# A change to a kernel

A Trainium2 kernel in raw Bass. Each change is traced through the code before it is run; then its result is given, and at the end why.

## The inputs

From the reference program:

~~~python
kernel_name = 'mk_conv_preact_d2_conv_nhwc768_r4_5d087d'
~~~

The reference program's inputs, by name, type and shape:

~~~text
x: float32 [16, 32, 32, 192]
L0_conv_w_qkv: float32 [576, 192]
L0_conv_b_qkv: float32 [576]
L0_conv_w_proj: float32 [192, 192]
L0_conv_b_proj: float32 [192]
L0_conv_rel_pos_h: float32 [63, 16]
L0_conv_rel_pos_w: float32 [63, 16]
L1_conv_registers: float32 [16, 192]
L1_conv_qkv_w: float32 [576, 192]
L1_conv_qkv_b: float32 [576]
L1_conv_out_w: float32 [192, 192]
L1_conv_out_b: float32 [192]
~~~

## The kernel

This version passes the check below. Parts that the changes do not touch are left out, as marked.

~~~python
import concourse.bass as bass
from concourse import mybir
from contextlib import ExitStack
B, H, W, C = 16, 32, 32, 192
S = H * W
NH, D = 12, 16
G, GH = 3, 4
TT = S // 128
CH = C // 2
REG = 16
KW = S + 32
WIN = 7
# ... lines 13 to 28 stand in the diff
    return isinstance(image, int) and image == n
def start_row(q):
    return min(max(q - WIN // 2, 0), H - WIN)
def key_rows(qt):
    return start_row(4 * qt), start_row(4 * qt + 3) + WIN
def query_rows(kt):
    seen = [q for q in range(H) if start_row(q) <= 4 * kt + 3 and start_row(q) + WIN > 4 * kt]
    return seen[0], seen[-1] + 1
def max_jobs(layer, image, g):
    return [("max", layer, image, g, n) for n in range(ITEMS[layer] + 1)]
def rel_jobs(image, g):
    return [("rel", 0, image, g, n) for n in range(RELS)]
def stat_jobs(layer, image):
    return [("stat", layer, image, 0, n) for n in range(2)]
def among(jobs, few, at, step):
    out, before = [], 0
    for n, job in enumerate(few):
        here = int(len(jobs) * (at + n * step))
        out += jobs[before:here] + [job]
# ... lines 48 to 64 stand in the diff
            after += [[at + k for k in ks] for ks in spread(part, steps, 0 if g else SKIP[layer])]
            at += len(part)
    for g in range(G):
# ... lines 68 to 76 stand in the diff
    if i0 is not None:
        last = sum(first, [])
# ... lines 79 to 85 stand in the diff
    if n0 is not None:
        yield "prep", 0, n0, None, none
    if i0 is not None:
        yield "stats", 1, i0, None, none
    if i1 is not None:
        yield from mains(1, i1, coming) if i0 is not None else mains(1, i1, *first[1:], [])
        yield "out", 1, i1, None, none
# ... lines 93 to 99 stand in the diff
    yield "jobs", 0, 0, None, (coming, [list(range(len(coming)))])
    yield from block_stages(0, None, 1)
def after_loop():
    yield from block_stages(B - 1, B - 2, None)
    yield from block_stages(None, B - 1, None)
def attention_kernel(nc, x, wqkv0, bqkv0, wo0, bo0, relh, relw, regs, wqkv1, bqkv1, wo1, bo1, out):
    F32, F16 = mybir.dt.float32, mybir.dt.float16
# ... lines 107 to 110 left out
    ctx = ExitStack()
    with ctx:
        def sb(name, shape, dt=F32):
            return ctx.enter_context(nc.sbuf_tensor(name, shape, dt))
        def sem(name):
# ... lines 116 to 122 stand in the diff
        vreg = sb("vreg", [128, G, 128])
        probs = sb("probs", [128, RING, GH, 512])
        onorm = probs[:, 0, 0:3, :].rearrange("p a n -> p (a n)").rearrange("p (t c) -> p t c", t=TT)
# ... lines 126 to 132 stand in the diff
        LO = flat[:, G * S // 2:G * S].bitcast(F16).rearrange("p (g n) -> p g n", g=G)
        WT = [sb(f"WT{n}", [CH + 1, 2, 3 * C]) for n in range(2)]
# ... lines 135 to 141 stand in the diff
        st = sb("st", [CH, 2, 2])
        gs = sb("gs", [CH, 2, 2])
        nrm = sb("nrm", [CH, 4, 2])
        epsc = sb("epsc", [CH, 2])
        negh = sb("negh", [CH, 2])
        scratch = sb("scratch", [CH, 5])
        negone = sb("negone", [CH, 2])
        mx = sb("mx", [128, GH * TT, 2])
# ... lines 150 to 168 stand in the diff
        xin_in, xres_in = sem("xin_in"), sem("xres_in")
        pool_steps = sems("pool_steps")
        stat_done = sems("stat_done")
        stat_used = sems("stat_used")
        nb_done = sems("nb_done")
        xT_done = sems("xT_done")
        xn_act, xn_dve = sems("xn_act"), sems("xn_dve")
        qk_done = sems("qk_done")
        hi_done, lo_done = sems("hi_done"), sems("lo_done")
        v_done = sems("v_done")
# ... lines 179 to 184 stand in the diff
        mrow_in = [[sem(f"mrow_in{g}_l{n}") for g in range(G)] for n in range(2)]
        st_done = sems("st_done")
        p_done = sems("p_done")
        pv_done = sems("pv_done")
# ... lines 189 to 192 left out
        ob_done = sems("ob_done")
        obc_done = sems("obc_done")
        y_done = sems("y_done")
        res_done = sems("res_done")
# ... lines 197 to 207 stand in the diff
        consts_done = sem("consts_done")
        rows_done = sem("rows_done")
        rows_in = sem("rows_in")
        tr_done = sem("tr_done")
        wt_done = sem("wt_done")
        kb_done = sem("kb_done")
        tab_done = sem("tab_done")
        tabhi_done = sem("tabhi_done")
# ... lines 216 to 220 left out
        pool_chain = sem("pool_chain")
# ... lines 222 to 232 left out
        def consumed(job):
            kind, layer, image, group, n = job
            if kind == "rel":
                return rello_done, (image * G + group) * RELS + n + 1
            if kind == "stat":
                return stat_used[layer], image * 2 + n + 1
# ... lines 239 to 252 stand in the diff
                if take_wait:
                    take_wait((hi_done, lo_done).index(ready) + (0 if groups == 1 else 2))
            for k, (lo, hi) in enumerate(((0, 1), (1, G))):
                for n, (dst, r, src) in enumerate(copies):
                    if n == 0:
                        wait(hi_done, hi)
                    elif src is LO and copies[n - 1][2] is HI:
                        wait(lo_done, hi)
                    for j in range(GH):
                        row = part * GC + D * j
                        queue.dma_start(dst[r:r + D, GH * lo + j:GH * hi:GH, 0:S],
                                        src[row:row + D, lo:hi, :]).then_inc(done[k], 16)
        @block.sync
        def _(sp):
            sp.dma_start(xin[:], x_t[0]).then_inc(xin_in, 16)
            for n in range(2):
                if n:
                    sp.wait_ge(tr_done, 24)
                sp.dma_start(wnat, WQKV[n].rearrange("(m p) c -> p m c", p=GC)).then_inc(w_in[n], 16)
                sp.dma_start(wonat, WO[n].rearrange("(m p) c -> p m c", p=GC)).then_inc(w_in[n], 16)
                bias = BQKV[n].rearrange("(a n) -> a n", a=1)
                for k in range(2):
                    sp.dma_start(qk_cols(WT[n][CH:CH + 1, 1, :], k),
                                 bias[:, k * C:(k + 1) * C].rearrange("a (g c) -> a g c", g=G)).then_inc(w_in[n], 16)
                sp.dma_start(WT[n][CH:CH + 1, 1, 2 * C:3 * C], bias[:, 2 * C:3 * C]).then_inc(w_in[n], 16)
# ... lines 278 to 293 stand in the diff
                    sp.dma_start(A1[r:r + 32, :, :],
                                 mask[:, n:n + 1, :].broadcast_to((32, NH, S))).then_inc(rows_in, 16)
                for h in range(NH):
                    sp.dma_start(K1[112:113, h, :], ones).then_inc(rows_in if h < NH - 1 else out_in, 16)
                sp.wait_ge(regkv_done, 1)
# ... lines 299 to 313 stand in the diff
                        sp.dma_start(A[layer][r:r + 1, GH * group:GH * group + GH, :],
                                     mrow[layer][:, group, :]).then_inc(mrow_in[layer][group], 16)
                if kind == "main" and L == 0 and g == 0 and not is_image(im, B - 1):
                    sp.wait_ge(xT_done[0], im * 4 + 4)
                    sp.dma_start(xin[:], x_t[im + 1]).then_inc(xin_in, 16)
                if kind == "main" and L == 0 and g == 1:
                    if not is_image(im, 0):
                        sp.wait_ge(xT_done[1], im * 4)
# ... lines 322 to 329 left out
        def _(pool):
            step = [0]
            def chained(ins):
                step[0] += 1
                ins.then_inc(pool_chain, 1)
                pool.wait_ge(pool_chain, step[0])
# ... lines 336 to 339 left out
            chained(nc.gpsimd.affine_select(out=ident[:], in_=ident[:], compare_op=ALU.not_equal, fill=1.0,
                                            base=0, pattern=[[-1, 128]], channel_multiplier=1))
            chained(nc.gpsimd.memset(flip, 0.0))
            chained(nc.gpsimd.affine_select(out=flip, in_=flip, compare_op=ALU.not_equal, fill=1.0,
                                            base=-62, pattern=[[1, 63]], channel_multiplier=1))
            chained(nc.gpsimd.memset(gmat[:], 1.0 / (CG * S)))
            gv = gmat[:].rearrange("p (a b) -> p a b", b=CG)
            chained(nc.gpsimd.affine_select(out=gv, in_=gv, compare_op=ALU.is_ge, fill=0.0, base=0,
                                            pattern=[[-CG, CH // CG], [0, CG]], channel_multiplier=1))
# ... lines 349 to 357 stand in the diff
            pool.wait_ge(consts_done, 1)
            def static_rows():
                for n, v in ((0, 1.0), (1, 1.0), (2, BIG), (3, BIG)):
                    chained(nc.gpsimd.memset(oneh[:, n, :], v))
                    o = oneh[:, n, :].rearrange("p (a b) -> p a b", b=W)
# ... lines 363 to 365 left out
                R = WIN // 2
                for n in range(2):
                    chained(nc.gpsimd.memset(mask[:, n, :], 0.0))
                    m = mask[:, n, :].rearrange("p (a b) -> p a b", b=W)
                    def select(lo, hi, base, step_q, cm):
                        sub = m[:, lo:hi, :] if n == 0 else m[:, :, lo:hi]
                        pat = [[step_q, hi - lo], [0, W]] if n == 0 else [[0, H], [step_q, hi - lo]]
                        chained(nc.gpsimd.affine_select(out=sub, in_=sub, compare_op=ALU.is_ge, fill=-BIG,
                                                        base=base, pattern=pat, channel_multiplier=cm))
# ... lines 375 to 382 left out
            def statistics(L, im):
# ... lines 384 to 415 left out
                tt(nrm[:, 3, :], nrm[:, 3, :], negone[:], ALU.mult).then_inc(nb_done[L], 1)
                assert step[0] == POOL_STEPS
            def stage(kind, L, im, g, jobs):
                if kind == "stats":
                    statistics(L, im)
# ... lines 421 to 427 stand in the diff
                    pool.wait_ge(res_done[0], im * 4 + 4)
                    pool.wait_ge(out_in, im * 16 + 16)
                    take_wait()
                    nc.gpsimd.tensor_copy(x1[:], xres[:]).then_inc(x1_copied, 1)
            run_stages(pool, stage)
        @block.scalar
        def _(act):
            def copy(out_, in_, scale=1.0):
                return nc.scalar.activation(out_, in_, ACT.Copy, scale=scale)
            for n in range(2):
                act.wait_ge(w_in[n], 16 * 6)
                kb = qk_cols(WT[n][CH:CH + 1, 1, :], 1)
                copy(kb, kb, D ** -0.5).then_inc(kb_done, 1)
                for t in range(24):
                    m, c = t // 2, t % 2
                    act.wait_ge(tr_done, 24 * n + t + 1)
                    if m < 6:
                        dst = qk_cols(WT[n][0:CH, c, :], m // G)[:, m % G, :]
                    elif m < 9:
                        dst = WT[n][0:CH, c, m * GC:(m + 1) * GC]
# ... lines 448 to 454 stand in the diff
                    for k in range(2):
                        act.wait_ge(q_in[pl][k], (pi + 1) * PER_Q[pl])
                        act.wait_ge(k_in[pl][k], (pi + 1) * PER_K[pl])
            def stage(kind, L, im, g, jobs):
                if kind == "prep":
                    act.wait_ge(nb_done[L], im + 1)
                    for half in range(2):
                        act.wait_ge(xT_done[L], im * 4 + 2 * half + 1)
                        nc.scalar.activation(xn[0:CH, 0, 512 * half:512 * half + 512], P[0:CH, half, :], ACT.Identity,
                                             bias=nrm[:, 3, 0:1], scale=nrm[:, 2, 0:1]).then_inc(xn_act[L], 1)
                    for m, b in enumerate((6, 4, 0)):
                        act.wait_ge(qk_done[L], im * G + m + 1)
                        copy(HI[:, m, :], banks(b, 2)).then_inc(hi_done[L], 1)
                    for n, b in enumerate((2, 3, 6, 7)):
                        act.wait_ge(v_done[L], im * 4 + n + 1)
                        copy(V[L][:, 2 * n:2 * n + 2, :, 0:D],
                             P[:, b, 0:2 * C].rearrange("p (t h d) -> p t h d", t=2, h=NH)).then_inc(vc_done[L], 1)
                    prepared.append((L, im))
                if kind == "jobs":
# ... lines 474 to 508 stand in the diff
                copy(oraw[:, g, half * 512:(half + 1) * 512], P[:, 6 + half, :]).then_inc(o_done[L], 1)
            run_stages(act, stage)
        @block.vector
        def _(dve):
            V_ = nc.vector
            V_.memset(xn[CH:CH + 1, :, :], 1.0)
            V_.memset(P[:, 6:8, :], 0.0)
            V_.memset(K0[96:97, :, :], 1.0)
            V_.memset(K1[0:64, :, S:KW], 0.0)
# ... lines 518 to 534 stand in the diff
            dve.wait_ge(reghi_done, 1)
            V_.tensor_tensor(rlo, P[0:GC, 0:G, 0:32], rhi, ALU.subtract)
            for j in range(GH):
                r = slice(32 * j, 32 * j + 32)
                last = V_.tensor_copy(vreg[r, :, 32 * j:32 * j + D],
                                      P[r, 3, 0:C].rearrange("p (g c) -> p g c", g=G)[:, :, D * j:D * j + D])
            last.then_inc(regkv_done, 1)
            def stage(kind, L, im, g, jobs):
                if kind == "prep":
                    dve.wait_ge(nb_done[L], im + 1)
                    for half in range(2):
                        dve.wait_ge(xT_done[L], im * 4 + 2 * half + 2)
                        V_.tensor_scalar(xn[0:CH, 1, 512 * half:512 * half + 512], P[0:CH, 2 + half, :],
                                         nrm[:, 2, 1:2], nrm[:, 3, 1:2], ALU.mult, ALU.add).then_inc(xn_dve[L], 1)
                    for m, b in enumerate((6, 4, 0)):
                        dve.wait_ge(hi_done[L], im * G + m + 1)
                        V_.tensor_tensor(LO[:, m, :], banks(b, 2), HI[:, m, :],
                                         ALU.subtract).then_inc(lo_done[L], 1)
                for at in sum(jobs[1], []):
                    job = jobs[0][at]
# ... lines 555 to 564 stand in the diff
                        V_.tensor_copy((st, gs)[n][:].rearrange("p a b -> p (a b)"),
                                       P[0:CH, job_bank(at), 0:4]).then_inc(used, 1)
                        continue
                    dve.wait_ge(smax_done[layer], value)
                    bank = P[:, job_bank(at), :]
                    if n == ITEMS[layer]:
                        V_.tensor_scalar(mrow[layer][:, group, :], bank[0:GH * TT, 0:128], -1.0, None,
                                         ALU.mult).then_inc(used, 1)
# ... lines 573 to 577 left out
                    else:
                        lo, hi = key_rows(n % TT)
# ... lines 580 to 603 left out
        def _(pe):
            mm = nc.tensor.matmul
# ... lines 606 to 609 left out
            for n in range(2):
                pe.wait_ge(w_in[n], 16 * 6)
                for t in range(24):
                    m, c = t // 2, t % 2
                    if 24 * n + t >= 4:
                        pe.wait_ge(wt_done, 24 * n + t - 3)
                    src = wnat[:, m, :] if m < 9 else wonat[:, m - 9, :]
# ... lines 617 to 625 stand in the diff
            pe.wait_ge(kb_done, 2)
            pe.wait_ge(regT_done, 1)
            for g in range(G):
                chunks(P[0:GC, g, 0:32], lambda k, s: qk_cols(WT[1][0:k, s, :], 1)[:, g, :],
                       lambda k, s: regT[0:k, s, 0:32])
            chunks(P[:, 3, 0:C], lambda k, s: regT[0:k, s, :],
                   lambda k, s: WT[1][0:k, s, 2 * C:3 * C]).then_inc(reg_done, 1)
            pe.wait_ge(regkv_done, 1)
            def project(L, im):
                src = xin if L == 0 else xres
# ... lines 636 to 676 left out
            def run_job(jobs, at):
                what, layer, image, group, n = jobs[0][at]
                if at >= JOBS:
                    pe.wait_ge(*consumed(jobs[0][at - JOBS]))
                if what == "stat":
                    bank = P[0:CH, job_bank(at), :]
                    if n == 0:
                        pe.wait_ge(pool_steps[layer], image * POOL_STEPS + SUM_STEPS)
                        for c in range(2):
                            for k in range(2):
                                last = mm(bank[:, 2 * c + k:2 * c + k + 1], xsum[:, k, c * CH:(c + 1) * CH],
                                          onecol[:], start=True, stop=True)
                    else:
                        pe.wait_ge(*consumed(jobs[0][at][:4] + (0,)))
# ... lines 691 to 717 stand in the diff
                    else:
                        pe.wait_ge(*consumed(jobs[0][at - 1]))
                    last = nc.tensor.transpose(bank[0:GH * TT, 0:128], mxc[:], ident[:])
                elif layer == 0:
                    h, qt, half = GH * group + n // (2 * TT), n // 2 % TT, n % 2
                    last = mm(bank, A0[0:ROWS_MAX[0], h, 128 * qt:128 * qt + 128],
                              K0[0:ROWS_MAX[0], h, half * 512:(half + 1) * 512], start=True, stop=True)
                else:
                    h, qt = GH * group + n // TT, n % TT
                    lo, hi = key_rows(qt)
                    cols = W * (hi - lo)
                    lhs = A1[0:ROWS_MAX[1], h, 128 * qt:128 * qt + 128]
                    mm(bank[:, 0:cols], lhs, K1[0:ROWS_MAX[1], h, W * lo:W * hi], start=True, stop=True)
                    last = mm(bank[:, cols:cols + REG], lhs, K1[0:ROWS_MAX[1], h, S:S + REG], start=True, stop=True)
                last.then_inc(smax_done[layer], 1)
            def jobs_read(jobs):
# ... lines 734 to 744 stand in the diff
                    pe.wait_ge(p_done[L], base + ends[u])
                    slot = (g * UNITS[L] + u) % RING
                    if g == 0 and u == 0:
                        banks_read(2)
                    if g and u % (TT, UNITS[1])[L] == 0:
                        pe.wait_ge(o_done[L], im * 6 + 2 * g - (0 if L or u else 1))
                    if L == 0:
                        half, kt = u // TT, u % TT
                        for j in range(GH):
                            last = mm(P[32 * j:32 * j + D + 1, 6 + half, :], V[0][:, kt, GH * g + j, :],
                                      probs[:, slot, j, :], start=(kt == 0), stop=(kt == TT - 1))
                    elif u == 0:
                        for half in range(2):
                            last = mm(P[:, 6 + half, :], vreg[:, g, :], probs[:, slot, half, :],
                                      start=True, stop=False, skip_group_check=True)
                    else:
                        kt = u - 1
                        lo, hi = (W * r for r in query_rows(kt))
                        for half in range(2):
                            a, b = max(lo, 512 * half), min(hi, 512 * half + 512)
                            for j in range(GH if a < b else 0):
                                last = mm(P[32 * j:32 * j + D + 1, 6 + half, a - 512 * half:b - 512 * half],
                                          V[1][:, kt, GH * g + j, :], probs[:, slot, j, a - lo:b - lo],
# ... lines 768 to 776 stand in the diff
                        if L == 0:
# ... lines 778 to 800 stand in the diff
                if g == G - 1:
                    jobs_read(jobs)
            def deliver(L, im):
                for t in range(TT):
                    if t % 4 == 0:
                        pe.wait_ge(o_done[L], im * 6 + 5 + t // 4)
                    for g in range(G):
                        last = nc.tensor.transpose(P[:, t, 128 * g:128 * g + 128],
                                                   oraw[:, g, 128 * t:128 * t + 128], ident[:])
                    last.then_inc(ot_done[L], 1)
                for q in range(2):
                    pe.wait_ge(on_done[L], im * 2 + q + 1)
                    for t in range(4 * q, 4 * q + 4):
                        for c in range(2):
                            last = nc.tensor.transpose(P[0:CH, 2 * q + c, 128 * (t % 4):128 * (t % 4) + 128],
# ... lines 816 to 845 left out
def kernel(**inputs):
# ... lines 847 to 852 left out
    for name in _INS:
        a = _np.ascontiguousarray(inputs[name])
        arrays[f"in_{name}_dram"] = a
        args.append(nc.dram_tensor(f"in_{name}_dram", a.shape, _mybir.dt.from_np(a.dtype), kind="ExternalInput").ap())
# ... lines 857 to 860 left out
~~~

## The check

Each version is built for the chip and then run in the instruction-level simulator with its race detector on. The run must end, and the outputs must be finite and agree with the reference within bounds. A version can fail by a data race, a semaphore race, a deadlock, NaN or inf, wrong values, a read of memory that it has not written, or a refusal by the build. The simulator fills memory that was never written with NaN and refuses most reads of bytes that still belong to an earlier tile. The race detector takes semaphore waits and drains, with what follows from them, as order. Queue order serves between TensorE's matmuls and transposes, except in the row-tile case below; on another engine it does not order a compute instruction's write after an earlier compute instruction's read, whatever the distance. It also counts as data races, when nothing orders them, two engines on one PSUM bank and 32-partition quadrant, reads included; two matmuls from different row tiles of one tiling mode into one bank and quadrant; and two Pool instructions in which different Q7 cores both read or both write the same 16 partitions, the cores being counted from each operand's start partition. A wait on an engine's compute instruction covers its earlier compute instructions. Most reads of SBUF or PSUM bytes last written under another tensor's name are refused, padding included.

## Change 1, to the kernel above

~~~diff
--- before.py
+++ after.py
@@ -13,16 +13,19 @@
 EPS = 1e-5
 BIG = 60000.0
 ROWS_MAX = (96, 112)
-ROWS_LO = 96
+ROWS = 113
 GC = GH * D
 CG = C // 32
-RELS = H // 4
+RELS = 4
+QB = S // 4
+FIRST_REL, FIRST_MAX = (12, 44, 70), 32
 UNITS = (16, 9)
 STEPS = (64, 34)
+EVICTIONS = (32, 34)
 ITEMS = (GH * TT * 2, GH * TT)
 HALF_UNITS = ((TT, 2 * TT), (6, 9))
 SKIP = (6, 0)
-SCORES, JOBS = 3, 3
+SCORES, JOBS = 4, 2
 TAIL = 3
 RING = 2
 def is_image(image, n):
@@ -48,17 +51,34 @@
         before = here
     return out + jobs[before:]
 def work(jobs):
-    return sum({"rel": 12, "stat": 1, "max": (6, 4)[j[1]]}[j[0]] for j in jobs)
+    return sum({"stat": 1, "max": (6, 4)[j[1]]}[j[0]] for j in jobs)
 def spread(jobs, steps, first):
     after, at = [[] for _ in range(steps)], 0
     for k, job in enumerate(jobs):
         after[first + at * (steps - TAIL - first) // work(jobs)].append(k)
         at += work([job])
     return after
+def prepared(image):
+    return sum((rel_jobs(image, g) for g in range(G)), []) + max_jobs(0, image, 0)
+def prepared_at(coming):
+    after, maxes = [[] for _ in range(G * STEPS[1])], [k for k, job in enumerate(coming) if job[0] == "max"]
+    steps = G * STEPS[1] - TAIL - FIRST_MAX
+    places = [0] * len(coming)
+    for at, k in enumerate(maxes):
+        places[k] = FIRST_MAX + at * steps // len(maxes)
+    for k, job in enumerate(coming):
+        if job[0] == "rel":
+            places[k] = FIRST_REL[job[3]] + job[4]
+        if job[0] == "stat":
+            places[k] = G * STEPS[1] * (6 + job[4]) // 10
+    order = sorted(range(len(coming)), key=lambda k: places[k])
+    for k, was in enumerate(order):
+        after[places[was]].append(k)
+    return [coming[was] for was in order], after
 def mains(layer, image, *parts):
     steps, full = STEPS[layer], sum(parts, [])
     if len(parts) == 1:
-        after = spread(full, G * steps, SKIP[layer])
+        full, after = prepared_at(full)
     else:
         after, at = [], 0
         for g, part in enumerate(parts):
@@ -68,9 +88,9 @@
         yield "main", layer, image, g, (full, after[steps * g:steps * (g + 1)])
 def block_stages(i0, i1, n0):
     none = ([], [])
-    coming = rel_jobs(n0, 0) + among(max_jobs(0, n0, 0), rel_jobs(n0, 1), 0.0, 1 / RELS) if n0 is not None else []
+    coming = prepared(n0) if n0 is not None else []
     if i0 is not None:
-        coming = among(coming, stat_jobs(1, i0), 0.6, 0.1)
+        coming = coming + stat_jobs(1, i0)
     first = [max_jobs(1, i1, g) for g in range(G)] if i1 is not None else [[]]
     if i1 is not None:
         yield "prep", 1, i1, None, none
@@ -79,7 +99,7 @@
         if n0 is not None:
             yield "stats", 0, n0, None, none
             last = among(last, stat_jobs(0, n0), 0.4, 0.1)
-        yield from mains(0, i0, among(max_jobs(0, i0, 1), rel_jobs(i0, 2), 0.0, 1 / RELS), max_jobs(0, i0, 2), last)
+        yield from mains(0, i0, max_jobs(0, i0, 1), max_jobs(0, i0, 2), last)
         yield "out", 0, i0, None, none
     else:
         yield "jobs", 1, i1, None, (first[0], [list(range(len(first[0])))])
@@ -93,7 +113,7 @@
     else:
         yield "jobs", 0, n0, None, (coming, [list(range(len(coming)))])
 def before_loop():
-    coming = rel_jobs(0, 0) + max_jobs(0, 0, 0) + rel_jobs(0, 1)
+    coming = prepared(0)
     yield "stats", 0, 0, None, ([], [])
     yield "jobs", 0, 0, None, (stat_jobs(0, 0), [[0, 1]])
     yield "prep", 0, 0, None, ([], [])
@@ -116,7 +136,8 @@
             return ctx.enter_context(nc.semaphore(name))
         def sems(name):
             return [sem(f"{name}_l0"), sem(f"{name}_l1")]
-        A0, B0, K0 = (sb(n, [128, NH, S], F16) for n in ("A0", "B0", "K0"))
+        A0, K0 = (sb(n, [128, NH, S], F16) for n in ("A0", "K0"))
+        B0, E0 = sb("B0", [128, NH // 2, S], F16), sb("E0", [128, S], F16)
         A1, K1 = sb("A1", [128, NH, S], F16), sb("K1", [128, NH, KW], F16)
         A = (A0, A1)
         V = [sb(f"V{n}", [128, TT, NH, D + 1]) for n in range(2)]
@@ -126,7 +147,7 @@
         xin = sb("xin", [128, TT, C])
         xres = sb("xres", [128, TT, C])
         x1 = sb("x1", [128, TT, C])
-        xn = sb("xn", [CH + 1, 2, S])
+        xn = sb("xn", [128, 2, S])
         oraw = sb("oraw", [128, G, S])
         flat = oraw[:].rearrange("p g n -> p (g n)")
         HI = flat[:, 0:G * S // 2].bitcast(F16).rearrange("p (g n) -> p g n", g=G)
@@ -135,7 +156,10 @@
         WOT = [sb(f"WOT{n}", [CH + 1, 2, C]) for n in range(2)]
         ident = sb("ident", [128, 128])
         gmat = sb("gmat", [CH, CH])
-        RT = sb("RT", [32, 2, 64], F16)
+        Z = sb("Z", [128, 2, 2, 64, 4], F16)
+        QA = sb("QA", [128, 2 * GH, QB], F16)
+        rello = sb("rello", [128, 2, GH, QB], F16)
+        relhi = xn[:, 0, :].bitcast(F16).rearrange("p (k h q) -> p k h q", k=2, h=GH)
         xsum = sb("xsum", [128, 2, C])
         xsq = sb("xsq", [128, C])
         onecol = sb("onecol", [128, 1])
@@ -150,19 +174,18 @@
         mxc = sb("mxc", [128, GH * TT])
         mrow = [sb(f"mrow{n}", [GH * TT, G, 128], F16) for n in range(2)]
         rcp = sb("rcp", [128, 2, 4, NH])
-        notlo = sb("notlo", [32, 1])
         wnat = flat[0:GC, 0:9 * C].rearrange("p (m c) -> p m c", m=9)
         wonat = flat[0:GC, 9 * C:12 * C].rearrange("p (m c) -> p m c", m=3)
-        rtab = flat[0:63, 12 * C:12 * C + 64].rearrange("p (k c) -> p k c", k=2)
-        rnat = flat[:, 13 * C:14 * C]
-        flip = flat[0:63, 14 * C:14 * C + 63]
-        ktmp = xn[0:32, 0, 0:64].bitcast(F16)
+        rtab = flat[0:63, 12 * C:12 * C + 256].rearrange("p (k c) -> p k c", k=2)
+        rnat = flat[:, 12 * C + 256:13 * C + 256]
+        flip = flat[0:63, 14 * C + 64:14 * C + 127]
         oneh = probs[0:32, 0, :, :].bitcast(F16).rearrange("p m n -> p (m n)").rearrange("p (m n) -> p m n", m=4)
         mask = probs[0:32, 1, :, :].bitcast(F16).rearrange("p m n -> p (m n)").rearrange("p (m n) -> p m n", m=4)
         ones = x1[0:1, :, :].bitcast(F16).rearrange("p t c -> p (t c)")[:, 0:KW]
         rhi = x1[0:GC, 4, 0:48].bitcast(F16).rearrange("p (g n) -> p g n", g=G)
         regT = x1[0:CH + 1, 6:8, 0:128]
         rlo = x1[0:GC, 5, 0:48].bitcast(F16).rearrange("p (g n) -> p g n", g=G)
+        ktmp = x1[:, 4, 64:128].bitcast(F16).rearrange("p (k n) -> p k n", k=2)
         P = ctx.enter_context(nc.psum_tensor("P", [128, 8, 512], F32))
         def banks(a, n, rows=128):
             return P[0:rows, a:a + n, :].rearrange("p b n -> p (b n)")
@@ -179,6 +202,8 @@
         vc_done = sems("vc_done")
         q_in, k_in = ([[sem(f"{n}_l{m}_set{k}") for k in range(2)] for m in range(2)] for n in ("q_in", "k_in"))
         rel_done, relhi_done, rello_done = sem("rel_done"), sem("relhi_done"), sem("rello_done")
+        qa_in = [sem(f"qa_in_set{k}") for k in range(2)]
+        relhi_in, rello_in = ([sem(f"{n}_in{g}") for g in range(G)] for n in ("relhi", "rello"))
         smax_done = sems("smax_done")
         smax_used = sems("smax_used")
         comb_done = sem("comb_done")
@@ -197,11 +222,12 @@
         x1_copied = sem("x1_copied")
         out_in = sem("out_in")
         PER_ITEMS = [G * (n + 1) for n in ITEMS]
-        PER_STEPS = [G * n for n in STEPS]
+        PER_STEPS = [G * n for n in EVICTIONS]
         PER_UNITS = [G * n for n in UNITS]
-        PER_Q, PER_K = (16 * 16, 12 * 16), (8 * 16, 12 * 16)
+        PER_Q, PER_K = (12 * 16, 12 * 16), (12 * 16, 12 * 16)
         SUM_STEPS, POOL_STEPS = 3 * TT - 2, 3 * TT - 2 + 5
-        ROWS_IN = (6 + NH - 1 + 12) * 16
+        PER_QA, PER_REL = 4 * 16, (8 * 16, 16 * 16)
+        ROWS_IN = (10 + NH - 1 + 12) * 16
         w_in = sems("w_in")
         tab_in = sem("tab_in")
         scratch_zero = sem("scratch_zero")
@@ -239,14 +265,12 @@
             return smax_used[layer], image * PER_ITEMS[layer] + group * (ITEMS[layer] + 1) + n + 1
         def job_bank(at):
             return SCORES + at % JOBS
-        def rel_views(at, g, n, *operands):
-            heads = slice(GH * g, GH * g + GH)
-            rows, cols = (P[r:r + 32, job_bank(at), :].rearrange("p (a h q) -> p a h q", a=4, h=GH) for r in (32, 64))
-            yield (rows.rearrange("p a h q -> p h a q"),
-                   *(t[32:64, heads, 128 * n:128 * n + 128].rearrange("p h (a q) -> p h a q", a=4) for t in operands))
-            yield (cols.rearrange("p a h q -> p h q a"),
-                   *(t[64:96, heads, 0:S].rearrange("p h (q w) -> p h q w", w=W)[:, :, :, 4 * n:4 * n + 4]
-                     for t in operands))
+        def rel_view(at, n, operand):
+            bank, part = P[:, job_bank(at), :], n % 2
+            t = operand[:, n // 2, :, :].rearrange("p h (b w) -> p h b w", w=W)
+            if n // 2 == 0:
+                return bank.rearrange("p (b h w) -> p h b w", b=4, h=GH), t[:, :, 4 * part:4 * part + 4, :]
+            return bank.rearrange("p (w h b) -> p h b w", w=16, h=GH), t[:, :, :, 16 * part:16 * part + 16]
         def rows_to_operands(queue, L, im, part, copies, done, take_wait=None):
             def wait(ready, groups):
                 queue.wait_ge(ready[L], im * G + groups)
@@ -278,16 +302,18 @@
                 sp.dma_start(WOT[n][CH:CH + 1, 1, :], BO[n].rearrange("(a n) -> a n", a=1)).then_inc(w_in[n], 16)
                 if n == 0:
                     for k, t in enumerate((relh, relw)):
-                        for half in range(2):
-                            sp.dma_start(rtab[:, k, half * D:(half + 1) * D], t).then_inc(tab_in, 16)
+                        for copy in range(8):
+                            sp.dma_start(rtab[:, k, copy * D:(copy + 1) * D], t).then_inc(tab_in, 16)
                     sp.wait_ge(scratch_zero, 1)
                     for j in range(GH):
                         sp.dma_start(rnat[32 * j:32 * j + REG, :], regs).then_inc(tab_in, 16)
             def static_rows():
                 sp.wait_ge(rows_done, 1)
-                for r, n in ((32, 0), (64, 1)):
+                for r, n in ((0, 0), (32, 1)):
                     sp.dma_start(K0[r:r + 32, :, :],
                                  oneh[:, n:n + 1, :].broadcast_to((32, NH, S))).then_inc(rows_in, 16)
+                    for tile in range(2):
+                        sp.dma_start(E0[64 * tile + r:64 * tile + r + 32, :], oneh[:, n, :]).then_inc(rows_in, 16)
                 for r, n in ((48, 0), (80, 1)):
                     sp.dma_start(K1[r:r + 32, :, 0:S],
                                  oneh[:, 2 + n:3 + n, :].broadcast_to((32, NH, S))).then_inc(rows_in, 16)
@@ -299,15 +325,43 @@
                 for r, src in ((0, rhi), (16, rlo), (32, rhi)):
                     for j in range(GH):
                         sp.dma_start(K1[r:r + D, j:NH:GH, S:KW], src[D * j:D * j + D, :, :]).then_inc(rows_in, 16)
+            def query_blocks(im, k):
+                sp.wait_ge(q_in[0][k], (im + 1) * PER_Q[0])
+                heads = (slice(0, GH), slice(GH, NH))[k]
+                for a in range(4):
+                    sp.dma_start(QA[32 * a:32 * a + 32, 0:GH * (k + 1), :],
+                                 A0[64:96, heads, QB * a:QB * a + QB]).then_inc(qa_in[k], 16)
+            def rel_rows_hi(group):
+                for table in range(2):
+                    for a in range(4):
+                        sp.dma_start(A0[32 * table:32 * table + 32, GH * group:GH * group + GH, QB * a:QB * a + QB],
+                                     relhi[a:128:4, table, :, :]).then_inc(relhi_in[group], 16)
+            def rel_rows_lo(group):
+                pairs = slice(GH // 2 * group, GH // 2 * group + GH // 2)
+                for table in range(2):
+                    for tile in range(2):
+                        r = 64 * tile + 32 * table
+                        for a in range(4):
+                            sp.dma_start(B0[r:r + 32, pairs, QB * a:QB * a + QB],
+                                         rello[a:128:4, table, tile:GH:2, :]).then_inc(rello_in[group], 16)
             def stage(kind, L, im, g, jobs):
                 if kind == "prep":
-                    rows_to_operands(sp, L, im, 0, (((A0, 0, HI), (A0, 16, HI), (B0, 0, LO), (B0, 16, LO)),
+                    rows_to_operands(sp, L, im, 0, (((A0, 64, HI), (A0, 97, HI), (A0, 80, LO)),
                                                     ((A1, 0, HI), (A1, 16, HI), (A1, 32, LO)))[L], q_in[L])
+                    if L == 0:
+                        query_blocks(im, 0)
                     if L == 0 and is_image(im, 0):
                         static_rows()
                 for at in sum(jobs[1], []):
                     job = jobs[0][at]
                     what, layer, image, group, n = job
+                    if what == "rel" and n == RELS - 1:
+                        sp.wait_ge(relhi_done, consumed(job)[1])
+                        rel_rows_hi(group)
+                        sp.wait_ge(*consumed(job))
+                        if group == 0:
+                            query_blocks(image, 1)
+                        rel_rows_lo(group)
                     if what == "max" and n == ITEMS[layer]:
                         sp.wait_ge(*consumed(job))
                         r = ROWS_MAX[layer]
@@ -349,9 +403,7 @@
             chained(nc.gpsimd.affine_select(out=gv, in_=gv, compare_op=ALU.is_ge, fill=0.0, base=CG - 1,
                                             pattern=[[CG, CH // CG], [0, CG]], channel_multiplier=-1))
             nc.gpsimd.memset(onecol[:], 1.0)
-            nc.gpsimd.memset(negone[:], -1.0)
-            chained(nc.gpsimd.memset(notlo[:], -1.0))
-            chained(nc.gpsimd.memset(notlo[0:D, :], 0.0))
+            chained(nc.gpsimd.memset(negone[:], -1.0))
             chained(nc.gpsimd.memset(regT[CH:CH + 1, :, :], 0.0))
             nc.gpsimd.memset(regT[CH:CH + 1, 1, :].rearrange("p (j r) -> p j r", j=GH)[:, :, 0:REG],
                              1.0).then_inc(consts_done, 1)
@@ -421,7 +473,7 @@
                     if L == 0 and is_image(im, 0):
                         static_rows()
                 if kind == "prep":
-                    rows_to_operands(pool, L, im, 1, (((K0, 0, HI), (K0, 16, LO)),
+                    rows_to_operands(pool, L, im, 1, (((K0, 64, HI), (K0, 80, HI), (K0, 97, LO)),
                                                       ((K1, 0, HI), (K1, 32, HI), (K1, 16, LO)))[L], k_in[L],
                                      take_wait)
                 if kind == "prep" and L == 1:
@@ -448,7 +500,12 @@
                     else:
                         dst = WOT[n][0:CH, c, (m - 9) * GC:(m - 8) * GC]
                     copy(dst, P[0:CH, t % 4, 0:GC], D ** -0.5 if m // G == 1 else 1.0).then_inc(wt_done, 1)
-            prepared = []
+            prepared, related = [], []
+            def rel_moved():
+                while related:
+                    image = related.pop()
+                    act.wait_ge(relhi_in[G - 1], (image + 1) * PER_REL[0])
+                    act.wait_ge(rello_in[G - 1], (image + 1) * PER_REL[1])
             def rows_moved():
                 while prepared:
                     pl, pi = prepared.pop()
@@ -474,35 +531,52 @@
                     for at in sum(jobs[1], []):
                         high_part(jobs[0][at], at)
                     rows_moved()
+                    rel_moved()
                 if kind == "main":
-                    base, ubase = im * PER_STEPS[L] + g * STEPS[L], im * PER_UNITS[L] + g * UNITS[L]
-                    step = 0
+                    base, ubase = im * PER_STEPS[L] + g * EVICTIONS[L], im * PER_UNITS[L] + g * UNITS[L]
+                    step, evicted = 0, 0
                     after = jobs[1]
                     for u in range(UNITS[L]):
                         if u >= RING or g:
                             act.wait_ge(pv_done[L], ubase + u - RING + 1)
-                        for j in range(2 if L and u == 0 else GH):
-                            act.wait_ge(st_done[L], base + step + 1)
-                            n = 512 if L == 0 or u == 0 else W * (query_rows(u - 1)[1] - query_rows(u - 1)[0])
-                            nc.scalar.activation(probs[:, (g * UNITS[L] + u) % RING, j, 0:n],
-                                                 P[:, (g * STEPS[L] + step) % SCORES, 0:n],
-                                                 ACT.Exp).then_inc(p_done[L], 1)
-                            for at in after[step]:
-                                high_part(jobs[0][at], at)
-                            step += 1
+                        slot = (g * UNITS[L] + u) % RING
+                        for j in range(0, 2 if L and u == 0 else GH, 1 if L else 2):
+                            act.wait_ge(st_done[L], base + evicted + 1)
+                            if L == 0:
+                                nc.scalar.activation(probs[:, slot, j:j + 2, :],
+                                                     P[:, 2 * (evicted % 2):2 * (evicted % 2) + 2, :],
+                                                     ACT.Exp).then_inc(p_done[L], 1)
+                            else:
+                                n = 512 if u == 0 else W * (query_rows(u - 1)[1] - query_rows(u - 1)[0])
+                                nc.scalar.activation(probs[:, slot, j, 0:n],
+                                                     P[:, (g * STEPS[L] + step) % SCORES, 0:n],
+                                                     ACT.Exp).then_inc(p_done[L], 1)
+                            evicted += 1
+                            for _ in range(1 if L else 2):
+                                for at in after[step]:
+                                    high_part(jobs[0][at], at)
+                                step += 1
                         if u == HALF_UNITS[L][0] + 1:
                             copy_out(L, im, g, ubase, 0)
                     copy_out(L, im, g, ubase, 1)
                 if kind == "out":
+                    rel_moved()
                     for half in range(2):
                         act.wait_ge(ob_done[L], im * 2 + half + 1)
                         copy(xn[0:CH, :, half * 512:(half + 1) * 512],
                              P[0:CH, 2 * half:2 * half + 2, :]).then_inc(obc_done[L], 1)
             def high_part(job, at):
-                if job[0] == "rel":
+                what, layer, image, group, n = job
+                if what == "rel":
+                    if n == 0 and not (group == 0 and is_image(image, 0)):
+                        before = image if group == 0 else image + 1
+                        act.wait_ge(relhi_in[group - 1], before * PER_REL[0])
+                        act.wait_ge(rello_in[group - 1], before * PER_REL[1])
                     act.wait_ge(rel_done, consumed(job)[1])
-                    for src, dst in rel_views(at, job[3], job[4], A0):
-                        copy(dst, src).then_inc(relhi_done, 1)
+                    src, dst = rel_view(at, n, relhi)
+                    copy(dst, src).then_inc(relhi_done, 1)
+                    if n == RELS - 1 and group == G - 1:
+                        related.append(image)
             def copy_out(L, im, g, ubase, half):
                 rows_moved()
                 act.wait_ge(pv_done[L], ubase + HALF_UNITS[L][half])
@@ -518,17 +592,20 @@
             V_.memset(K1[64:112, :, S:KW], 0.0)
             for n in range(2):
                 V_.memset(V[n][:, :, :, D:D + 1], 1.0)
+            V_.memset(Z[:], 0.0)
             V_.memset(vreg[:], 0.0).then_inc(dve_set, 1)
             dve.wait_ge(dve_set, 1)
             for j in range(GH):
                 V_.memset(vreg[32 * j:32 * j + REG, :, 32 * j + D:32 * j + D + 1], 1.0).then_inc(dve_set, 1)
             dve.wait_ge(tab_done, 1)
             for k in range(2):
-                V_.tensor_copy(ktmp[:, 64 * k:64 * k + 63], P[0:32, 4 + k, 0:63]).then_inc(tabhi_done, 1)
+                V_.tensor_copy(ktmp[:, k, 0:63], P[:, 4 + k, 0:63]).then_inc(tabhi_done, 1)
             dve.wait_ge(tabhi_done, 2)
-            for k in range(2):
-                V_.scalar_tensor_tensor(RT[:, k, 0:63], ktmp[:, 64 * k:64 * k + 63], notlo[:, 0:1],
-                                        P[0:32, 4 + k, 0:63], ALU.mult, ALU.add)
+            for a in range(4):
+                r = slice(32 * a, 32 * a + 32)
+                for k, lo, hi in ((0, 24 - 8 * a, 63 - 8 * a), (1, 0, 63)):
+                    V_.tensor_copy(Z[r, k, 0, 0:hi - lo, a], P[r, 4 + k, lo:hi])
+                    V_.tensor_tensor(Z[r, k, 1, 0:hi - lo, a], P[r, 4 + k, lo:hi], ktmp[r, k, lo:hi], ALU.subtract)
             V_.tensor_copy(regT[0:CH, :, :], P[0:CH, 4:6, 128:256]).then_inc(regT_done, 1)
             dve.wait_ge(reg_done, 1)
             V_.tensor_copy(rhi, P[0:GC, 0:G, 0:32]).then_inc(reghi_done, 1)
@@ -555,10 +632,9 @@
                     what, layer, image, group, n = job
                     used, value = consumed(job)
                     if what == "rel":
-                        for k, (src, low, high) in enumerate(rel_views(at, group, n, B0, A0)):
-                            dve.wait_ge(relhi_done, 2 * value - 1 + k)
-                            last = V_.tensor_tensor(low, src, high, ALU.subtract)
-                        last.then_inc(used, 1)
+                        dve.wait_ge(relhi_done, value)
+                        (src, high), (_, low) = rel_view(at, n, relhi), rel_view(at, n, rello)
+                        V_.tensor_tensor(low, src, high, ALU.subtract).then_inc(used, 1)
                         continue
                     if what == "stat":
                         dve.wait_ge(stat_done[layer], value)
@@ -617,9 +693,9 @@
                     nc.tensor.transpose(P[0:CH, t % 4, 0:GC], src[:, c * CH:(c + 1) * CH],
                                         ident[0:GC, 0:GC]).then_inc(tr_done, 1)
                 if n == 0:
-                    pe.wait_ge(tab_in, 16 * 8)
+                    pe.wait_ge(tab_in, 16 * 20)
                     for k in range(2):
-                        mm(P[0:32, 4 + k, 0:63], rtab[:, k, :], flip, start=True, stop=True)
+                        mm(P[:, 4 + k, 0:63], rtab[:, k, :], flip, start=True, stop=True)
                         last = nc.tensor.transpose(P[0:CH, 4 + k, 128:256], rnat[:, k * CH:(k + 1) * CH], ident[:])
                     last.then_inc(tab_done, 1)
             pe.wait_ge(wt_done, 48)
@@ -691,27 +767,33 @@
                         last = mm(bank[:, 0:4], gmat[:], st[:].rearrange("p a b -> p (a b)"), start=True, stop=True)
                     last.then_inc(stat_done[layer], 1)
                     return
+                bank = P[:, job_bank(at), :]
+                if what == "rel":
+                    if n == 0 and group < 2:
+                        pe.wait_ge(qa_in[group], (image + 1) * PER_QA)
+                    first = GH if group == G - 1 else 0
+                    q = QA[:, first:first + GH, :].rearrange("p h (b w) -> p h b w", w=W)
+                    part, cols = n % 2, 128 if n // 2 == 0 else 32
+                    for b in range(512 // cols):
+                        for s in range(2):
+                            if n // 2 == 0:
+                                hb = 4 * part + b
+                                x, rhs = 7 - hb, q[:, :, hb, :]
+                            else:
+                                w = 16 * part + b
+                                x, rhs = W - 1 - w, q[:, :, :, w]
+                            lhs = Z[:, n // 2, s, x:x + 32, :].rearrange("p x a -> p (x a)")
+                            last = mm(bank[:, cols * b:cols * b + cols], lhs, rhs, start=(s == 0), stop=(s == 1))
+                    last.then_inc(rel_done, 1)
+                    return
                 if n == 0 and group < 2:
                     pe.wait_ge(q_in[layer][group], (image + 1) * PER_Q[layer])
-                    if what == "max":
-                        pe.wait_ge(k_in[layer][group], (image + 1) * PER_K[layer])
-                    if what == "max" and layer == 0 and is_image(image, 0):
+                    pe.wait_ge(k_in[layer][group], (image + 1) * PER_K[layer])
+                    if layer == 0 and is_image(image, 0):
                         pe.wait_ge(rows_in, ROWS_IN)
                         pe.wait_ge(out_in, 16)
-                if what == "rel":
-                    mm(P[0:32, job_bank(at), 0:1], ident[:, 0:32], ident[:, 0:1], start=True, stop=True)
-                    heads = slice(GH * group, GH * group + GH)
-                    for a in range(4):
-                        m = 4 * n + a
-                        for q, first in ((A0, True), (B0, False)):
-                            for k, rhs in enumerate((q[0:32, heads, W * m:W * m + W], q[0:32, heads, m:S:W])):
-                                last = mm(P[32 + 32 * k:64 + 32 * k, job_bank(at), 128 * a:128 * a + 128],
-                                          RT[:, k, H - 1 - m:2 * H - 1 - m], rhs, start=first, stop=not first)
-                    last.then_inc(rel_done, 1)
-                    return
                 if layer == 0 and n == 0:
-                    pe.wait_ge(rello_done, (image * G + group + 1) * RELS)
-                bank = P[:, job_bank(at), :]
+                    pe.wait_ge(relhi_in[group], (image + 1) * PER_REL[0])
                 if n == ITEMS[layer]:
                     if layer == 0:
                         pe.wait_ge(comb_done, image * G + group + 1)
@@ -734,11 +816,12 @@
                 if jobs[0]:
                     pe.wait_ge(*consumed(jobs[0][-1]))
             def attend(L, im, g, jobs):
-                base, ubase = im * PER_STEPS[L] + g * STEPS[L], im * PER_UNITS[L] + g * UNITS[L]
+                base, ubase = im * PER_STEPS[L] + g * EVICTIONS[L], im * PER_UNITS[L] + g * UNITS[L]
                 pe.wait_ge(mrow_in[L][g], im * 16 + 16)
+                if L == 0:
+                    pe.wait_ge(rello_in[g], (im + 1) * PER_REL[1])
                 y_read()
-                R = ROWS_MAX[L] + 1
-                step = 0
+                step, evicted = 0, 0
                 after = jobs[1]
                 ends = []
                 def use(u):
@@ -768,9 +851,10 @@
                                           start=False, stop=(u == HALF_UNITS[1][half] - 1), skip_group_check=True)
                     last.then_inc(pv_done[L], 1)
                 for u in range(UNITS[L]):
-                    for j in range(2 if L and u == 0 else GH):
-                        if step >= SCORES or g:
-                            pe.wait_ge(p_done[L], base + step - SCORES + 1)
+                    for j in range(0, 2 if L and u == 0 else GH, 1 if L else 2):
+                        ring = SCORES if L else SCORES // 2
+                        if evicted >= ring or g:
+                            pe.wait_ge(p_done[L], base + evicted - ring + 1)
                         if g == 0 and step == 0:
                             banks_read(0)
                         bank, h = P[:, (g * STEPS[L] + step) % SCORES, :], GH * g + j
@@ -778,23 +862,29 @@
                             half, kt = u // TT, u % TT
                             q = slice(512 * half, 512 * half + 512)
                             k = slice(128 * kt, 128 * kt + 128)
-                            mm(bank, K0[0:R, h, k], A0[0:R, h, q], start=True, stop=False)
-                            last = mm(bank, K0[0:ROWS_LO, h, k], B0[0:ROWS_LO, h, q], start=False, stop=True)
+                            two = P[:, 2 * (evicted % 2):2 * (evicted % 2) + 2, :]
+                            for n in range(2):
+                                mm(two[:, n, :], K0[0:ROWS, h + n, k], A0[0:ROWS, h + n, q], start=True, stop=False)
+                            for n in range(2):
+                                r = slice(64 * n, 64 * n + 64)
+                                last = mm(two[:, n, :], E0[r, k], B0[r, h // 2, q], start=False, stop=True)
                         elif u == 0:
                             for jj in range(GH):
-                                last = mm(bank[32 * jj:32 * jj + 32, :], K1[0:R, GH * g + jj, S:KW],
-                                          A1[0:R, GH * g + jj, 512 * j:512 * j + 512], start=True, stop=True)
+                                last = mm(bank[32 * jj:32 * jj + 32, :], K1[0:ROWS, GH * g + jj, S:KW],
+                                          A1[0:ROWS, GH * g + jj, 512 * j:512 * j + 512], start=True, stop=True)
                         else:
                             lo, hi = (W * r for r in query_rows(u - 1))
-                            last = mm(bank[:, 0:hi - lo], K1[0:R, h, 128 * (u - 1):128 * u],
-                                      A1[0:R, h, lo:hi], start=True, stop=True)
+                            last = mm(bank[:, 0:hi - lo], K1[0:ROWS, h, 128 * (u - 1):128 * u],
+                                      A1[0:ROWS, h, lo:hi], start=True, stop=True)
                         last.then_inc(st_done[L], 1)
+                        evicted += 1
                         if g == 0 and step == 0:
                             banks_read(1)
-                        for at in after[step]:
-                            run_job(jobs, at)
-                        step += 1
-                    ends.append(step)
+                        for _ in range(1 if L else 2):
+                            for at in after[step]:
+                                run_job(jobs, at)
+                            step += 1
+                    ends.append(evicted)
                     if u:
                         use(u - 1)
                 use(UNITS[L] - 1)
~~~

### Trace

1. Hunks, in order.
 - Constants: ROWS=113, RELS=4, QB=256, FIRST_REL/FIRST_MAX, EVICTIONS=(32,34), SCORES=4, JOBS=2.
 - Schedule: `prepared`, `prepared_at`; `work` without "rel"; all rel jobs of an image go into `coming`.
 - SBUF: B0 halved; E0, Z, QA, rello added; `relhi` overlays `xn[:, 0, :]`; xn has 128 rows; rtab widens; rnat, flip, ktmp move; RT and notlo go.
 - Semaphores: qa_in, relhi_in, rello_in; PER_STEPS, PER_Q, ROWS_IN.
 - `rel_view` replaces `rel_views`.
 - SP: table loads, E0, `query_blocks`, `rel_rows_hi/lo`, A0 rows 64/97/80.
 - Pool: notlo dropped, K0 rows 64/80/97.
 - ACT: `rel_moved`, two-bank exps, one copy per rel.
 - DVE: Z build, one subtract per rel.
 - PE: rel by Z and QA; scores as a 113-row matmul plus a 64-row tile.

2. Space. B0 falls from 24576 to 12288 B per partition and RT gives 256. E0 adds 2048, Z 2·2·64·4·2=2048, QA 8·256·2=4096, rello 4096. Saved 12544+, added 12288. Widening xn to 128 rows adds nothing per partition. No growth.

3. Schedule. `prepared_at` has 3·34=102 places. Rel groups land at 12–15, 44–47, 70–73; the 65 max jobs at 32+at·67//65, from 32 to 32+64·67//65=97; stats at 61 and 71. All are below 102. With n0 None there are no max jobs and the division is never reached. The global `prepared` is shadowed by ACT's list only inside ACT's block. The first max of group 0 (32) follows rel group 0 (15).

4. Tables. rtab occupies flat 2304–2560, rnat 2560–2752, flip 2752–2815, below 3072 and disjoint. tab_in: 2·8+4=20, and PE waits `16 * 20`. The product is 128 rows, eight copies of 16. ktmp lies in x1 row 4, columns 64:128; rhi uses 0:48 there, regT rows 6–7, `ones` the first 528 words (through row 2). DVE fills Z with zeros, then `dve.wait_ge(dve_set, 1)` on the later vreg memset covers it. The ktmp reads wait for `tabhi_done, 2`.

5. Does Z give the same index as the removed `RT[:, k, H - 1 - m:2 * H - 1 - m]`? For row 8a+hb, `lo`=24-8a and x=7-hb: column 31-8a-hb+x', equal. The slice length is 39 and the highest read x+31=38. For columns x=31-w, highest 62 of 63. Output partition 4x'+a, and `relhi[a:128:4, ...]` picks the 32 keys of block a. Z holds table a only on rows 32a..32a+31, zero elsewhere, so QA block a meets only its own table. QA rows hold q high then q low against duplicated table rows, with s=0/1 the table's high and low parts. Complete.

6. Rel columns. Row table: 4 pieces of (h,w)=128; `rel_view` reads "(b h w)". Column table: 16 pieces of (h,b)=32; it reads "(w h b)". All 512 columns are written. Each piece's s=0/s=1 pair finishes before the next start; a start clears bits, not data, by the Trainium skill's PSUM page, so finished pieces stay.

7. QA hazards. `query_blocks(im,0)` waits q_in[0][0] at (im+1)·192: three copies × four DMAs ×16. The second load overwrites heads 0–3 of QA after `sp.wait_ge(*consumed(job))` for group 0, hence after its rel_done. PE waits qa_in[group] at 64 per image, four DMAs. Group 2 reads QA 4:8, heads 8–11, loaded with group 1's. The next image's QA load follows SP's wait on group 2's rello_done. Closed.

8. relhi inside xn: does it destroy the ones in row 96? relhi covers `xn[:, 0, :]`; the bias rows sit at `WT[n][CH:CH+1, 1, :]` and `WOT[n][CH:CH+1, 1, :]`, so row 96 matters in half 1. The chunk body is left out, but WT's row CH of half 0 has no printed writer, and `lambda k, s` passes a per-half row count; the printed lines speak for half 1 only.

9. xn ordering. ACT writes relhi after rel_done, and PE issued the projection earlier. Before group g, ACT waits relhi_in and rello_in of g-1; index -1 is group 2 with `before = image`. rello_in implies DVE's read of relhi, since SP issued it after rello_done. Before "out" rewrites xn, `rel_moved()` waits both of group 2: 2·4·16=128 and 2·2·4·16=256, matching PER_REL. The "jobs" stages do likewise. DVE's overwrite of rello needs relhi_done of the new job, behind the same ACT wait.

10. Deadlock across rel? PE's group 1 at 44 needs qa_in[1], which needs SP past place 15, which needs DVE and ACT at 15. ACT runs exp for a step and then that step's jobs; PE issued that score before the job. SP, DVE and ACT share the list order. In the preloop "jobs" list rel 0, 1, 2 precede the max jobs; SP reaches them after `static_rows`, whose waits are on setup. No cycle.

11. Operand rows. A0: 0–63 rel high, 64 q high, 80 q low, 96 −max, 97 q high. K0: one-hots, k high, k high, ones, k low. Together the three products. E0 tile rows 0/32 match B0's `64 * tile + 32 * table`; pair h//2 and `tile:GH:2` match head h+n. ROWS_IN: K0 2, E0 4, K1 2, A1 2 =10, plus 11 and 12. PE waits rows_in at the first max, relhi_in at each max n=0, rello_in in `attend`. B0 overwrites and those of A0's rows 0–63 follow the new rel_done, hence PE's earlier scores.

12. Row tiles. The E0 matmul on rows 0–63 writes bank 2e, the one on 64–127 bank 2e+1. So no bank meets two 64-row tiles of the E0 matmuls; the preceding 113-row matmul is another tiling mode and comes earlier in PE's queue. Accumulation keeps start on the 113-row one.

13. Score ring. L0: 32 evictions per group, even, so `2 * (evicted % 2)` agrees with banks (64g+step)%4. PE at evicted=2 waits p_done base+1, bank pair 0 freed; at g=1 it waits base−1, also right. L1: g=1 starts at bank 34%4=2, last used by step 30; p_done base−3 = 31. `ends` now counts evictions. ACT's probs write waits pv of u−2, issued after u−1's scores: no cycle.

14. First L0 step writes banks 0 and 1 after only `banks_read(0)`. Its body is left out. The printed projection puts m=2 in `banks(0, 2)`, read as one pair, so one lo_done count frees both; the call itself cannot be inspected.

15. Job banks 4 and 5. PE waits `consumed` of job at−2; for rel that is DVE's rello_done after ACT's copy. ACT and DVE do not read together: `dve.wait_ge(relhi_done, value)`, one increment per job now. Semaphores are raised for a next image only after PE has passed its present waits.

16. Forecast. Nothing printed breaks order, counts or indices. The riskiest new access is relhi in xn, closed by `rel_moved()` and the waits on relhi_in/rello_in. Residual doubt: `banks_read` and the left-out chunk body. A pass is expected.

Verdict before the run: it passes the check (chance of passing: 80 in 100).

### Result

The version passed the check. It also gave the right result on a Trainium2 chip.

## Why change 1 passed

A near version failed with a data race:

~~~text
RaceCondition: Serialization hazard (Pool instruction with Q7 core 6 writing SBUF partitions 96-111 then Pool instruction with Q7 core 0 writing SBUF partitions 96-111): the earlier instruction is Pool instruction #16 and engine Pool is only synchronized with Pool instructions through #15 when the current instruction issues; two Q7 cores both reading, or both writing, the same 16 SBUF partitions at the same time can corrupt data and hang the Pool engine (seen on trn2 hardware). Make the Pool engine wait for the earlier instruction's completion before it issues the current one.
Earlier instruction:
[cut]
~~~

From that version to this one:

~~~diff
--- before.py
+++ after.py
@@ -179,5 +179,5 @@
         rtab = flat[0:63, 12 * C:12 * C + 256].rearrange("p (k c) -> p k c", k=2)
         rnat = flat[:, 12 * C + 256:13 * C + 256]
-        flip = flat[0:63, 14 * C:14 * C + 63]
+        flip = flat[0:63, 14 * C + 64:14 * C + 127]
         oneh = probs[0:32, 0, :, :].bitcast(F16).rearrange("p m n -> p (m n)").rearrange("p (m n) -> p m n", m=4)
         mask = probs[0:32, 1, :, :].bitcast(F16).rearrange("p m n -> p (m n)").rearrange("p (m n) -> p m n", m=4)
@@ -404,5 +404,5 @@
                                             pattern=[[CG, CH // CG], [0, CG]], channel_multiplier=-1))
             nc.gpsimd.memset(onecol[:], 1.0)
-            nc.gpsimd.memset(negone[:], -1.0)
+            chained(nc.gpsimd.memset(negone[:], -1.0))
             chained(nc.gpsimd.memset(regT[CH:CH + 1, :, :], 0.0))
             nc.gpsimd.memset(regT[CH:CH + 1, 1, :].rearrange("p (j r) -> p j r", j=GH)[:, :, 0:REG],
@@ -532,4 +532,5 @@
                         high_part(jobs[0][at], at)
                     rows_moved()
+                    rel_moved()
                 if kind == "main":
                     base, ubase = im * PER_STEPS[L] + g * EVICTIONS[L], im * PER_UNITS[L] + g * UNITS[L]
~~~

The place that could most easily have broken is the Pool setup, in an order that Pool's queue does not give. `nc.gpsimd.memset(onecol[:], 1.0)` starts at partition 0 and has 128 partitions, so core 6 writes 96–111. `regT[CH:CH + 1, :, :]` starts at partition 96 (CH is 192 // 2), so, counted from the operand's start, core 0 writes partition 96.

Before the change, `chained(nc.gpsimd.memset(notlo[:], -1.0))` stood between them. Its wait on pool_chain also covered the earlier onecol memset. The change deletes that memset and with it the wait. `chained(nc.gpsimd.memset(negone[:], -1.0))` puts a wait back in the same place, and a wait on an engine's compute instruction covers its earlier compute instructions.

The near version left negone unchained. Its message has core 6, then core 0, writing 96–111, with Pool "only synchronized with Pool instructions through #15". Instruction #16 is likely the onecol memset: negone has 96 partitions, so only cores 0 to 5 write it. The message does not name the tensors.

The rule comes from the check and the message. The Trainium skill's GPSIMD page says likewise that consecutive Pool instructions are no barrier between Q7 cores.

The trace in hindsight. The trace did not reach the decisive place. Of the Pool setup, step 1 records only "notlo dropped" and no later step takes it up, so the wait lost with notlo, and its return on negone, were never tested. Step 16 names relhi in xn as the riskiest access. The closures given for it in step 9 recount correctly: 128 and 256 match PER_REL, and the waits on relhi_in and rello_in precede the rewrite.

Steps 8 and 14 rested on left-out lines, the chunk body and `banks_read`, and said so. The pass shows that neither breaks the simulated run, and the chip run also gave the right result.

To carry over. When a removed Pool instruction carried a completion wait, check which earlier Pool writes that wait covered. Count Q7 cores from each operand's start partition, since a memset starting at partition 96 meets core 6 of a 128-partition one.
